# A change to a kernel

A Trainium2 kernel in raw Bass. Each change is traced through the code before it is run; then its result is given, and at the end why.

## The inputs

The reference program's inputs, by name, type and shape:

~~~text
x: float32 [8, 256, 256]
ctx_1024: float32 [8, 120, 256]
mask_BxSxS2_bk1: bool [8, 256, 120]
L0_xattn_Wq: float32 [256, 1024]
L0_xattn_bq: float32 [1024]
L0_xattn_Wk: float32 [256, 1024]
L0_xattn_bk: float32 [1024]
L0_xattn_Wv: float32 [256, 1024]
L0_xattn_bv: float32 [1024]
L0_xattn_Wo: float32 [1024, 256]
L0_xattn_bo: float32 [256]
L0_ffn_Wg: float32 [256, 8]
L0_ffn_W1: float32 [8, 256, 1024]
L0_ffn_b1: float32 [8, 1024]
L0_ffn_W2: float32 [8, 1024, 256]
L0_ffn_b2: float32 [8, 256]
L0_ffn_Ws1: float32 [256, 1024]
L0_ffn_bs1: float32 [1024]
L0_ffn_Ws2: float32 [1024, 256]
L0_ffn_bs2: float32 [256]
~~~

## The kernel

This version passes the check below. Parts that the changes do not touch are left out, as marked.

~~~python
import concourse.bass as bass
from concourse import mybir
from contextlib import ExitStack
F32 = mybir.dt.float32
F32R = mybir.dt.float32r
BF16 = mybir.dt.bfloat16
I32 = mybir.dt.int32
U32 = mybir.dt.uint32
U8 = mybir.dt.uint8
ALU = mybir.AluOpType
ACT = mybir.ActivationFunctionType
AX = mybir.AxisListType
def xattn_moe_kernel(nc, x, ctx_in, mask, wq, bq, wk, bk, wv, bv, wo, bo,
                     wg, w1, b1, w2, b2, ws1, bs1, ws2, bs2, out):
    B, S, C = x.shape
    SK = ctx_in.shape[1]
    HD = wq.shape[1]
    D = 64
    P = 128
    KC = C // P
    PAIRS = HD // P
    TILES = B * S // P
    GB = 2
    G = B // GB
    GT = TILES // G
    QT = S // P
    GW = GT * P
    N = G * PAIRS
# ... lines 29 to 31 left out
    NE = wg.shape[1]
    F = w1.shape[2]
    NF = F // P
    TE = TILES * NE
    NBLK = 2 * TILES + NE - 1
    NOBODY = B * S
    ROW = C + 9
    MASKED = -1e30
    U = 4
    XU = 6
    WCOLS = KC * HD
    HALF = HD // 2
    NBIAS = 3 * PAIRS + NF + NE * NF
    es = ExitStack()
    with es:
        def sem(name):
            return es.enter_context(nc.semaphore(name))
        def sb(name, shape, dt, stack=es):
            return stack.enter_context(nc.sbuf_tensor(name, shape, dt))
# ... lines 51 to 57 stand in the diff
        wq_lo, wq_hi = sb("wq_lo", [P, WCOLS], F32R, w), sb("wq_hi", [P, WCOLS], F32R, w)
        wo_lo, wo_hi = sb("wo_lo", [P, WCOLS], F32R, w), sb("wo_hi", [P, WCOLS], F32R, w)
        w.close()
        wv_raw, _wv = sb("wv_raw", [P, WCOLS], F32), sb("wv_rest", [P, WCOLS], F32)
        wk_raw, _wk = sb("wk_raw", [P, WCOLS], F32), sb("wk_rest", [P, WCOLS], F32)
        wq_raw, w1b1 = sb("wq_raw", [P, WCOLS], F32), sb("w1b1", [P, WCOLS], F32)
        wo_raw, w1b3 = sb("wo_raw", [P, WCOLS], F32), sb("w1b3", [P, WCOLS], F32)
        aT_hi = sb("aT_hi", [P, PAIRS, GW], F32R)
        aT_lo = sb("aT_lo", [P, PAIRS, GW], F32R)
        xT_hi = sb("xT_hi", [P, KC, GW], F32R)
        xT_lo = sb("xT_lo", [P, KC, GW], F32R)
        xg = sb("xg", [P, GT, C], F32)
        bias_t = sb("bias_t", [P, NBIAS], F32)
        brows = sb("brows", [NBIAS, P], F32)
        bo_bc = sb("bo_bc", [P, C], F32)
        bs2_bc = sb("bs2_bc", [P, C], F32)
        padrow = sb("padrow", [P, ROW], F32)
        startsi = sb("startsi", [P, NE], I32)
        ebi = sb("ebi", [P, 2, NBLK], I32)
        lg = sb("lg", [P, TILES, NE], F32)
# ... lines 78 to 86 left out
        epst = sb("epst", [P, GT], F32)
        nmax = sb("nmax", [P, 2, 2, GT], F32)
        ssum = sb("ssum", [P, 2, 2, GT], F32)
        rsum = sb("rsum", [P, 2, 2, GT], F32)
        below = sb("below", [P, P], BF16)
        onesb = sb("onesb", [P, P], BF16)
# ... lines 93 to 98 stand in the diff
        zg_lo = sb("zg_lo", [P, G - 1, KC, GW], F32R, z)
        a = ExitStack()
        ctxb = sb("ctxb", [SK, GB, C], F32, a)
        masku = sb("masku", [P, GT, SK], U8, a)
        maskb = sb("maskb", [P, GT, SK], BF16, a)
        cT_hi = sb("cT_hi", [P, KC, GB * SK], F32R, a)
        cT_lo = sb("cT_lo", [P, KC, GB * SK], F32R, a)
        vals = sb("vals", [SK, GB, HD], F32, a)
        qh = sb("qh", [P, 2, GW], F32, a)
        kh = sb("kh", [P, 2, GB * SK], F32, a)
        pT = sb("pT", [SK, 2, GT, P], F32, a)
# ... lines 110 to 115 stand in the diff
        xsT = sb("xsT", [P, 2, KC, P], F32, zm)
        yb = sb("yb", [P, 2, C], F32, zm)
        yw = sb("yw", [P, 2, C], F32, zm)
# ... lines 119 to 125 stand in the diff
        assign = sb("assign", [P, NE, TILES], BF16, am)
        inc = sb("inc", [P, NE, TILES], F32, am)
        pos = sb("pos", [P, NE, TILES], F32, am)
        falling = sb("falling", [P, NE], F32, am)
        blockno = sb("blockno", [P, NBLK], F32, am)
        cnti = sb("cnti", [P, NE], I32, am)
        blocks = sb("blocks", [P, NE], F32, am)
        ends = sb("ends", [P, NE], F32, am)
        starts = sb("starts", [P, NE], F32, am)
        cmpb = sb("cmpb", [P, NBLK, NE - 1], F32, am)
        ebf = sb("ebf", [P, NBLK], F32, am)
        place = sb("place", [P, 2, TILES], I32, am)
        nop = sb("nop", [P, 1], F32, am)
        am.close()
        zm.close()
        ps = ExitStack()
# ... lines 142 to 145 left out
        bank_t = [pb("bank_t0"), pb("bank_t1")]
        ps.close()
        bank_d = [bank_q, bank_k, bank_t[0], bank_t[1]]
        bank_h, bank_x, bank_y = bank_s, bank_o, bank_m
        names = """pad padded ve brow_in b_t biased bo_in bq_s xg_in mask_in ctx_in w_hi w_lo w_lo_pool wg_in wg_s bs2_in bs2_s const zeros iot
# ... lines 151 to 157 stand in the diff
        xs_in = [sem(f"xs_in{i}") for i in range(XU)]
        x_v = x.rearrange("b (t p) c -> p (b t) c", p=P)
        m_v = mask.rearrange("b (t p) k -> p (b t) k", p=P)
        ctx_v = ctx_in.rearrange("b k c -> k b c")
        out_f = out.rearrange("b s c -> (b s) c")
        out_v = out.rearrange("b (t p) c -> p (b t) c", p=P)
        rows_v = lambda w: w.rearrange("(k p) n -> p k n", p=P)
        halves = lambda t, h: t[:, :].rearrange("p (k n) -> p k n", k=KC)[:, :, h * HALF:(h + 1) * HALF]
        PIECES = []
        for name, h in (("k", 0), ("q", 0), ("v", 0), ("v", 1), ("q", 1), ("k", 1)):
            src, homes = {"q": (wq, (wq_raw, wq_lo, wq_hi)), "k": (wk, (wk_raw, wk_lo, wk_hi)), "v": (wv, (wv_raw, wv_lo, wv_hi))}[name]
            PIECES.append((rows_v(src)[:, :, h * HALF:(h + 1) * HALF],) + tuple(halves(t, h) for t in homes))
        PIECES.append((rows_v(wo),) + tuple(t[:, :].rearrange("p (k n) -> p k n", n=C) for t in (wo_raw, wo_lo, wo_hi)))
# ... lines 171 to 176 stand in the diff
        b1_all = bias_t[:, 3 * PAIRS + NF:].rearrange("p (e f) -> p e f", e=NE)
        def x_banks(g):
            return bank_q, bank_k if g else bank_o
        def zT(lo, g):
            if g == G - 1:
                return xT_lo if lo else xT_hi
            return (zg_lo if lo else zg_hi)[:, g, :, :]
        def three(o, st, mo, first, last):
            nc.tensor.matmul(o, st(0), mo(0), start=first, stop=False)
            nc.tensor.matmul(o, st(0), mo(1), start=False, stop=False)
            return nc.tensor.matmul(o, st(1), mo(0), start=False, stop=last)
# ... lines 188 to 193 left out
        POOL_LO = NF + NF // 2
# ... lines 195 to 199 left out
        at_assign, at_exp = [], []
        with nc.Block() as block:
            @block.sync
            def _(sp):
                def load_piece(i):
# ... lines 205 to 211 stand in the diff
                sp.dma_start(xg[:, :, :], x_v[:, 0:GT, :]).then_inc(s["xg_in"], 16)
                sp.dma_start(ctxb[:, :, :], ctx_v[:, 0:GB, :]).then_inc(s["ctx_in"], 16)
                for i in range(2):
                    load_piece(i)
# ... lines 216 to 222 stand in the diff
                    sp.wait_ge(s["xbo"], 2 * g)
# ... lines 224 to 240 stand in the diff
                    e = sp.value_load(ebi[0:1, 0, i:i + 1], min_val=0, max_val=NE - 1)
                    sp.dma_start(w1_home[i], w1[bass.ds(e, 1), :, :].rearrange("a (k p) n -> p (a k) n", p=P)).then_inc(w1_in[i], 16)
                store(1)
                sp.wait_ge(s["hp"], 3 * NF)
                sp.dma_start(b2_bc[:, :, :], b2.rearrange("(a e) c -> a e c", a=1).broadcast_to([P, NE, C])).then_inc(s["b2in"], 16)
                store(2)
# ... lines 247 to 257 stand in the diff
            def _(pool):
                pool.dma_start(bo_bc[:, :], bo.rearrange("(a n) -> a n", a=1).broadcast_to([P, C])).then_inc(s["bo_in"], 16)
                pool.dma_start(bs2_bc[:, :], bs2.rearrange("(a n) -> a n", a=1).broadcast_to([P, C])).then_inc(s["bs2_in"], 16)
                def rsqrt(stat):
                    pool.wait_ge(s["dv_ag"], stat * GT + GT)
# ... lines 263 to 265 left out
                def add_row(dst, src, row, done):
                    nc.gpsimd.tensor_tensor(dst, src, row[:, :].rearrange("p (a c) -> p a c", a=1).broadcast_to([P, 2, C]),
                                            ALU.add).then_inc(s[done], 1)
                def add_bo(g, h):
                    add_row(xall[:, g * GT + 2 * h:g * GT + 2 * h + 2, :], xg[:, 2 * h:2 * h + 2, :], bo_bc, "xbo")
# ... lines 271 to 274 left out
                def piece_lo(i, part=slice(None)):
                    pool.wait_ge(s["w_hi"], i + 1 + (part.start or 0) // 2)
                    raw, low, high = (v[:, part, :] for v in PIECES[i][1:])
                    nc.gpsimd.tensor_tensor(low, raw, high.bitcast(F32), ALU.subtract).then_inc(s["w_lo_pool"], 1)
                def scale(n):
                    for h in range(2):
                        pool.wait_ge(s["rc"], 2 * n + h + 1)
# ... lines 282 to 287 stand in the diff
                    nc.gpsimd.tensor_tensor(low[:, q], raw[:, q], high[:, q].bitcast(F32), ALU.subtract).then_inc(s[name + "_lo"], 1)
                nc.gpsimd.memset(mhalf[:, :], -0.5).then_inc(s["zeros"], 1)
                nc.gpsimd.memset(epst[:, :], EPS).then_inc(s["zeros"], 1)
                nc.gpsimd.memset(ident[:, :], 0.0).then_inc(s["zeros"], 1)
                nc.gpsimd.memset(identb[:, :], 0.0).then_inc(s["zeros"], 1)
# ... lines 293 to 299 left out
                pool.wait_ge(s["xg_in"], 16)
# ... lines 301 to 305 left out
                nc.gpsimd.iota(iotas[:, NE:NE + TILES], pattern=[[P, TILES]], base=0, channel_multiplier=1).then_inc(s["iot"], 1)
                nc.gpsimd.iota(iotas[:, NE + TILES:], pattern=[[1, NBLK]], base=0, channel_multiplier=0).then_inc(s["iot"], 1)
# ... lines 308 to 310 left out
                nc.gpsimd.memset(padrow[:, :], 0.0).then_inc(s["pad"], 1)
# ... lines 312 to 315 left out
                pool.wait_ge(s["pad"], 1)
                nc.gpsimd.memset(padrow[:, C:C + 1].bitcast(I32), NOBODY).then_inc(s["pad"], 1)
                for n in range(N):
                    g, p = n // PAIRS, n % PAIRS
                    scale(n)
                    if n in (1, 4, 5, 6):
                        c = (1, 4, 5, 6).index(n)
                        piece_lo(6, slice(2 * c, 2 * c + 2))
# ... lines 324 to 327 left out
                    if g + 1 < G and p in (2, 3):
                        pool.wait_ge(s["xg_in"], 16 * (g + 2))
                        add_bo(g + 1, p - 2)
                    if g + 1 < G and p == 4:
                        rsqrt(ln1_stat(g + 1))
                    if g and p in ((5, 6) if g + 1 < G else (3, 4)):
# ... lines 334 to 339 stand in the diff
                def hidden_lo(n):
                    pool.wait_ge(s["h_hi"], n + 1)
                    nc.gpsimd.tensor_tensor(hT_lo[:, n % NF, :], sh[:, n % 2, :], hT_hi[:, n % NF, :].bitcast(F32),
                                            ALU.subtract).then_inc(s["h_lo_pool"], 1)
                hidden_lo(0)
# ... lines 345 to 349 left out
                pool.wait_ge(s["placed"], 1)
                pool.wait_ge(s["padded"], 16)
                for t in range(TILES):
                    for c in range(2):
                        nc.gpsimd.indirect_dma_start(
                            out=slots, out_offset=bass.IndirectOffsetOnAxis(ap=place[:, c, t:t + 1].bitcast(U32), axis=0),
                            in_=xrows[:, t, :], in_offset=None).then_inc(s["scat"], 16)
                nc.gpsimd.memset(nop[:, :], 0.0).then_inc(s["nopped"], 1)
                last_token = pool.to_reg(B * S - 1)
                pool.wait_ge(s["outst"], 16 * G)
                for i in range(NBLK):
                    pool.wait_ge(s["yw_s"], i + 1)
                    if i:
                        pool.wait_ge(s["added"], 16 * i)
                    pool.wait_ge(s["nopped"], i + 1)
                    nc.gpsimd.tensor_tensor(nop[:, :], nop[:, :], nop[:, :], ALU.add).then_inc(s["nopped"], 1)
                    nc.gpsimd.indirect_dma_start(
                        out=out_f, out_offset=bass.IndirectOffsetOnAxis(ap=xs[:, i % XU, C:C + 1].bitcast(U32), axis=0),
                        in_=yw[:, i % 2, :], in_offset=None, bounds_check=last_token, oob_is_err=False,
                        compute_op=ALU.add).then_inc(s["added"], 16)
                pool.wait_ge(s["added"], 16 * NBLK)
            @block.vector
            def _(dve):
# ... lines 373 to 380 left out
                def normalize(tile, done, stat, dst, tiles=range(GT)):
                    dve.wait_ge(s["dv_rs"], stat + 1)
                    for t in tiles:
                        nc.vector.tensor_scalar(dst(t), tile(t), mv[:, t, 0:1], rstd[:, t:t + 1],
                                                ALU.subtract, ALU.mult).then_inc(s[done], 1)
                def piece_lo(i):
                    dve.wait_ge(s["w_hi"], i + 1)
                    _, raw, low, high = PIECES[i]
                    nc.vector.tensor_tensor(low, raw, high.bitcast(F32), ALU.subtract).then_inc(s["w_lo"], 1)
                def add_mask(g):
                    if g:
                        dve.wait_ge(s["sc"], g * PAIRS)
                    dve.wait_ge(s["mask_in"], 16 * (g + 1))
                    nc.vector.tensor_scalar(maskb[:, :, :], masku[:, :, :],
                                            MASKED, None, ALU.mult).then_inc(s["mb"], 1)
                def x_turned(g):
                    for k in range(KC):
                        dve.wait_ge(s["xt_hi"], g * KC + k + 1)
                        nc.vector.tensor_tensor(xT_lo[:, k, :], x_banks(g)[k][:, :], xT_hi[:, k, :].bitcast(F32),
                                                ALU.subtract).then_inc(s["xt_lo"], 1)
                def c_turned(g):
                    dve.wait_ge(s["ct_hi"], g + 1)
                    nc.vector.tensor_tensor(cT_lo[:, :, :].rearrange("p k n -> p (k n)"), bank_m[:, 0:KC * GB * SK],
                                            cT_hi[:, :, :].bitcast(F32).rearrange("p k n -> p (k n)"),
                                            ALU.subtract).then_inc(s["ct_lo"], 1)
                def values(g, h):
                    dve.wait_ge(s["vp"], 4 * g + 2 * h + 2)
                    nc.vector.tensor_copy(vals[:, 1, h * 512:(h + 1) * 512], (bank_m if g else bank_o, bank_t[1])[h][0:SK, :]).then_inc(s["v_dve"], 1)
                def k_out(n):
# ... lines 410 to 412 left out
                    nc.vector.tensor_scalar(kh[:, n % 2, :], bank_k[:, 0:GB * SK], bqk[:, 1, n % PAIRS:n % PAIRS + 1], None,
# ... lines 414 to 422 left out
                def pt_out(n):
                    for h in range(2):
                        dve.wait_ge(s["tp"], 2 * n + h + 1)
                        if n:
                            dve.wait_ge(s["pv"], n)
                        nc.vector.tensor_copy(pT[:, h, :, :].rearrange("p t q -> p (t q)"), bank_t[h][0:SK, :]).then_inc(s["pt"], 1)
                def a_lo(n):
                    dve.wait_ge(s["a_hi"], n + 1)
                    p = n % PAIRS
                    nc.vector.scalar_tensor_tensor(out=aT_lo[:, p, :], in0=bank_o[:, :], scalar=bqk[:, 2, p:p + 1],
                                                   in1=aT_hi[:, p, :].bitcast(F32), op0=ALU.add, op1=ALU.subtract).then_inc(s["a_lo"], 1)
                def residual(g, h):
                    dve.wait_ge(s["wo_d"], 2 * g + h + 1)
                    dve.wait_ge(s["xbo"], 2 * g + 2)
# ... lines 437 to 439 left out
                def z_lo(g, k, bank):
                    dve.wait_ge(s["z_hi"], g * KC + k + 1)
                    nc.vector.tensor_tensor(zT(1, g)[:, k, :], bank[:, :], zT(0, g)[:, k, :].bitcast(F32), ALU.subtract).then_inc(s["z_lo"], 1)
# ... lines 443 to 448 left out
                dve.wait_ge(s["xg_in"], 16)
# ... lines 450 to 460 left out
                for n in range(N):
# ... lines 462 to 491 left out
                    if n == 1:
                        dve.wait_ge(s["wg_in"], 17)
                        nc.vector.tensor_tensor(wg_lo[:, :, :], wg_raw[:, :, :], wg_hi[:, :, :].bitcast(F32), ALU.subtract).then_inc(s["wg_s"], 1)
# ... lines 495 to 503 left out
                    if g + 1 < G and p == 3:
                        dve.wait_ge(s["xg_in"], 16 * (g + 2))
# ... lines 506 to 509 left out
                    if g + 1 < G and p == 5:
                        dve.wait_ge(s["xbo"], 2 * (g + 2))
# ... lines 512 to 519 left out
                def link(ins):
                    steps[0] += 1
                    ins.then_inc(s["rdve"], 1)
                    dve.wait_ge(s["rdve"], steps[0])
                def over(v, n):
                    return v.rearrange("p (t a) -> p t a", a=1).broadcast_to([P, v.shape[1], n])
                dve.wait_ge(s["pv"], N)
                dve.wait_ge(s["iot"], 8)
                link(nc.vector.tensor_copy(falling[:, :], iotas[:, 0:NE]))
                link(nc.vector.tensor_copy(xrows[:, :, C].bitcast(I32), iotas[:, NE:NE + TILES]))
                link(nc.vector.tensor_copy(blockno[:, :], iotas[:, NE + TILES:]))
# ... lines 531 to 541 left out
                link(nc.vector.tensor_tensor(rt["d"][:, :, :], lg[:, :, :], over(rm["m"][:, :], NE), ALU.subtract))
                at_exp.append(steps[0])
                dve.wait_ge(s["rexp"], 1)
                link(nc.vector.tensor_reduce(rm["sum"][:, :], rt["p"][:, :, :], AX.X, ALU.add))
                link(nc.vector.reciprocal(rm["rs"][:, :], rm["sum"][:, :]))
                link(nc.vector.tensor_tensor(rt["p"][:, :, :], rt["p"][:, :, :], over(rm["rs"][:, :], NE), ALU.mult))
                fall = falling[:, :].rearrange("p (a e) -> p a e", a=1).broadcast_to([P, TILES, NE])
# ... lines 549 to 564 left out
                link(nc.vector.tensor_tensor(rm["w2"][:, :], rm["m2"][:, :], rm["rden"][:, :], ALU.mult))
                link(nc.vector.tensor_tensor(rt["eq"][:, :, :], rt["oh1"][:, :, :], over(rm["w1"][:, :], NE), ALU.mult))
                link(nc.vector.tensor_tensor(rt["tmp"][:, :, :], rt["oh2"][:, :, :], over(rm["w2"][:, :], NE), ALU.mult))
                link(nc.vector.tensor_tensor(xrows[:, :, C + 1:C + 1 + NE], rt["eq"][:, :, :], rt["tmp"][:, :, :], ALU.add))
                dve.wait_ge(s["rpre"], 1)
                pre = bank_m[:, 0:TE].rearrange("p (e t) -> p e t", t=TILES)
                tot = bank_m[:, TE:2 * TE].rearrange("p (e t) -> p e t", t=TILES)
                flat1 = lambda v: v.rearrange("p e t -> p (e t)")
                link(nc.vector.tensor_tensor_scan(flat1(inc[:, :, :]), flat1(reset[:, :, :]), bank_m[:, TE:2 * TE], 0.0, ALU.mult, ALU.add))
                link(nc.vector.tensor_scalar(cnti[:, :], inc[:, :, TILES - 1], float(P - 1), None, ALU.add))
# ... lines 575 to 577 left out
                link(nc.vector.tensor_tensor(starts[:, :], ends[:, :], blocks[:, :], ALU.subtract))
                link(nc.vector.tensor_tensor(pos[:, :, :], inc[:, :, :], tot, ALU.subtract))
                link(nc.vector.tensor_tensor(pos[:, :, :], pos[:, :, :], pre, ALU.add))
                link(nc.vector.scalar_tensor_tensor(out=pos[:, :, :], in0=over(starts[:, :], TILES), scalar=float(P),
# ... lines 582 to 587 left out
                nc.vector.tensor_copy(startsi[:, :], starts[:, :]).then_inc(s["placed"], 1)
                link(nc.vector.tensor_tensor(cmpb[:, :, :], over(blockno[:, :], NE - 1),
                                             starts[:, 1:NE].rearrange("p (a e) -> p a e", a=1).broadcast_to([P, NBLK, NE - 1]), ALU.is_ge))
                link(nc.vector.tensor_reduce(ebf[:, :], cmpb[:, :, :], AX.X, ALU.add))
                link(nc.vector.tensor_copy(ebi[:, 0, :], ebf[:, :]))
                dve.wait_ge(s["placed"], 1)
                nc.vector.tensor_scalar(ebi[:, 1, :], ebi[:, 0, :], 1, None, ALU.bitwise_and).then_inc(s["ebready"], 1)
                def shared_sum(g):
                    for t in range(GT):
                        dve.wait_ge(s["yp"], GT * g + t + 1)
# ... lines 598 to 600 left out
                        nc.vector.scalar_tensor_tensor(out=xa, in0=bank_d[t][:, 0:C], scalar=SHARED, in1=xa,
                                                       op0=ALU.mult, op1=ALU.add).then_inc(s["ysum"], 1)
                for g in range(G):
                    for f in range(NF):
                        n = g * NF + f
                        if n >= POOL_LO:
                            dve.wait_ge(s["h_hi"], n + 1)
                            nc.vector.tensor_tensor(hT_lo[:, f, :], sh[:, n % 2, :], hT_hi[:, f, :].bitcast(F32),
                                                    ALU.subtract).then_inc(s["h_lo_dve"], 1)
                        if g and f == (3 if g == 1 else 1):
                            shared_sum(g - 1)
                shared_sum(G - 1)
# ... lines 613 to 623 stand in the diff
                                            ALU.add).then_inc(s["yadd"], 1)
                    if i >= 2:
                        dve.wait_ge(s["added"], 16 * (i - 1))
                    dve.wait_ge(s["yadd"], i + 1)
# ... lines 628 to 634 stand in the diff
                row = 0
                for v in (bq, bk, bv, bs1):
                    r = v.rearrange("(a p) -> a p", p=P)
                    act.dma_start(brows[row:row + r.shape[0], :], r).then_inc(s["brow_in"], 16)
                    row += r.shape[0]
                act.dma_start(brows[row:, :], b1.rearrange("e (f p) -> (e f) p", p=P)).then_inc(s["brow_in"], 16)
                act.dma_start(wg_raw[:, :, :], wg.rearrange("(k p) n -> p k n", p=P)).then_inc(s["wg_in"], 16)
                def piece_hi(i, part=slice(None)):
                    act.wait_ge(wraw_in[i], 16)
                    nc.scalar.activation(PIECES[i][3][:, part, :], PIECES[i][1][:, part, :], ACT.Copy).then_inc(s["w_hi"], 1)
                def x_turned(g):
                    for k in range(KC):
                        act.wait_ge(s["xt"], g * KC + k + 1)
                        nc.scalar.activation(xT_hi[:, k, :], x_banks(g)[k][:, :], ACT.Copy).then_inc(s["xt_hi"], 1)
                def c_turned(g):
                    act.wait_ge(s["ct"], g + 1)
                    nc.scalar.activation(cT_hi[:, :, :], bank_m[:, 0:KC * GB * SK], ACT.Copy).then_inc(s["ct_hi"], 1)
                def values(g, h):
                    act.wait_ge(s["vp"], 4 * g + 2 * h + 1)
                    nc.scalar.activation(vals[:, 0, h * 512:(h + 1) * 512], (bank_m, bank_t[0])[h][0:SK, :], ACT.Copy).then_inc(s["v_act"], 1)
# ... lines 655 to 660 left out
                def exps(n):
                    for h in range(2):
# ... lines 663 to 665 left out
                        for t in range(GT):
                            st = (slice(None), n % 2, h, slice(t, t + 1))
                            last = nc.scalar.activation(pr[:, n % 2, h, t, :], bank_s[h][:, t * SK:(t + 1) * SK], ACT.Exp,
                                                        bias=nmax[st], accum_out=ssum[st])
                        last.then_inc(s["ex"], 1)
                def a_hi(n):
                    act.wait_ge(s["pv"], n + 1)
# ... lines 673 to 678 stand in the diff
                    nc.scalar.activation(lg[:, g * GT:(g + 1) * GT, :], bank_m[:, 0:GT * NE], ACT.Copy).then_inc(s["lgc"], 1)
                def shared_hi(name, raw, high, c):
                    act.wait_ge(s[name + "_in"], 16)
                    q = slice(c * 512, (c + 1) * 512)
                    nc.scalar.activation(high[:, q], raw[:, q], ACT.Copy).then_inc(s[name + "_hi"], 1)
# ... lines 684 to 688 left out
                nc.scalar.activation(bias_t[:, :], bank_s[1][:, 0:NBIAS], ACT.Copy).then_inc(s["biased"], 1)
# ... lines 690 to 693 left out
                for n in range(N):
# ... lines 695 to 707 left out
                    if n == 0:
# ... lines 709 to 712 left out
                        nc.scalar.activation(wg_hi[:, :, :], wg_raw[:, :, :], ACT.Copy).then_inc(s["wg_in"], 1)
                    if n in (1, 4, 5, 6):
                        c = (1, 4, 5, 6).index(n)
                        piece_hi(6, slice(2 * c, 2 * c + 2))
# ... lines 717 to 723 left out
                    if g + 1 == G and 2 <= p < 6:
                        shared_hi("ws1", wv_raw, wv_hi, p - 2)
                a_hi(N - 2)
                logits_out(G - 2)
                a_hi(N - 1)
                for c in range(4):
                    shared_hi("ws2", wk_raw, wk_hi, c)
                for n in range(G * NF):
                    f = n % NF
# ... lines 733 to 737 left out
                    nc.scalar.activation(hT_hi[:, f, :], sh[:, n % 2, :], ACT.Copy).then_inc(s["h_hi"], 1)
# ... lines 739 to 741 left out
                    if n == NF - 1:
                        act.wait_ge(s["rdve"], at_exp[0])
                        nc.scalar.activation(rt["p"][:, :, :], rt["d"][:, :, :], ACT.Exp).then_inc(s["rexp"], 1)
                act.wait_ge(s["ebready"], 1)
                def load(i):
                    if i >= XU:
                        act.wait_ge(s["added"], 16 * (i - XU + 1))
                    act.dma_start(xs[:, i % XU, :], slots[i * P:(i + 1) * P, :]).then_inc(xs_in[i % XU], 16)
                    e = act.value_load(ebi[0:1, 0, i:i + 1], min_val=0, max_val=NE - 1)
                    act.dma_start(w1_home[i % U], w1[bass.ds(e, 1), :, :].rearrange("a (k p) n -> p (a k) n", p=P)).then_inc(w1_in[i % U], 16)
                def silu(i):
                    act.wait_ge(s["b1_c"], i + 1)
                    for h in range(2):
                        act.wait_ge(s["g1"], 2 * i + h + 1)
                        for c in range(NF // 2):
                            f = h * NF // 2 + c
# ... lines 758 to 763 stand in the diff
                rows_t(0)
                silu(0)
                rows_t(1)
                for i in range(NBLK):
                    if i + 1 < NBLK:
                        silu(i + 1)
                    if i + 2 < NBLK:
                        rows_t(i + 2)
                    if i + 3 < NBLK:
                        load(i + 3)
            @block.tensor
            def _(pe):
                def turn_rows(g):
# ... lines 777 to 780 left out
                    for k in range(KC):
                        for t in range(GT):
                            src = xg[:, t, k * P:(k + 1) * P] if g else xrows[:, t, k * P:(k + 1) * P]
                            last = nc.tensor.transpose(x_banks(g)[k][:, t * P:(t + 1) * P], src, ident[:, :])
                        last.then_inc(s["xt"], 1)
                def turn_context(g):
                    pe.wait_ge(s["ctx_in"], 16 * (g + 1))
                    if g >= 2:
                        pe.wait_ge(s["lgc"], g - 1)
                    for k in range(KC):
                        for b in range(GB):
                            o = (k * GB + b) * SK
                            last = nc.tensor.transpose(bank_m[:, o:o + SK], ctxb[:, b, k * P:(k + 1) * P], ident[0:SK, 0:SK])
                    last.then_inc(s["ct"], 1)
# ... lines 795 to 797 left out
                def project_values(g, h, b):
# ... lines 799 to 804 left out
                    for k in range(KC):
                        last = three((bank_m if g or b == 0 else bank_o, bank_t[b])[h][0:SK, :],
                                     lambda lo: (cT_lo if lo else cT_hi)[:, k, b * SK:(b + 1) * SK],
                                     lambda lo: cols(wv_lo if lo else wv_hi, HD)[:, k, h * 512:(h + 1) * 512], k == 0, k == KC - 1)
                    last.then_inc(s["vp"], 1)
                def query(n):
# ... lines 811 to 817 left out
                    for k in range(KC):
                        if p == 0:
                            pe.wait_ge(s["xt_lo"], g * KC + k + 1)
                        last = three(bank_q[:, :], lambda lo: cols(wq_lo if lo else wq_hi, HD)[:, k, p * P:(p + 1) * P],
                                     lambda lo: (xT_lo if lo else xT_hi)[:, k, :], k == 0, k == KC - 1)
                    last.then_inc(s["qk_q"], 1)
                def key(n):
# ... lines 825 to 833 left out
                    for k in range(KC):
                        last = three(bank_k[:, 0:GB * SK], lambda lo: cols(wk_lo if lo else wk_hi, HD)[:, k, p * P:(p + 1) * P],
                                     lambda lo: (cT_lo if lo else cT_hi)[:, k, :], k == 0, k == KC - 1)
                    last.then_inc(s["qk_k"], 1)
# ... lines 838 to 840 left out
                def scores(n):
                    pe.wait_ge(s["q_s"], n + 1)
                    pe.wait_ge(s["k_s"], n + 1)
                    if n % PAIRS == 0:
                        pe.wait_ge(s["mb"], n // PAIRS + 1)
# ... lines 846 to 849 left out
                    for t in range(GT):
                        b = t // QT
                        for h in range(2):
                            r = slice(h * D, (h + 1) * D)
                            last = nc.tensor.matmul(bank_s[h][:, t * SK:(t + 1) * SK], qh[r, n % 2, t * P:(t + 1) * P],
                                                    kh[r, n % 2, b * SK:(b + 1) * SK], start=False, stop=t == GT - 1)
                    last.then_inc(s["sc"], 1)
                def transposes(n):
                    for h in range(2):
# ... lines 859 to 863 left out
                        for t in range(GT):
                            last = nc.tensor.transpose(bank_t[h][0:SK, t * P:(t + 1) * P], pr[:, n % 2, h, t, :], ident[:, :])
                        last.then_inc(s["tp"], 1)
                def attend(n):
# ... lines 868 to 876 left out
                    for b in range(GB):
                        for h in range(2):
                            c = (2 * p + h) * D
                            last = nc.tensor.matmul(bank_o[h * D:(h + 1) * D, b * S:(b + 1) * S], vals[:, b, c:c + D],
                                                    pT[:, h, b * QT:(b + 1) * QT, :], start=True, stop=True)
                    last.then_inc(s["pv"], 1)
                def project_out(g):
# ... lines 884 to 888 left out
                    for h in range(2):
                        for t in range(2):
                            for p in range(PAIRS):
# ... lines 892 to 894 left out
                                last = three((bank_m, bank_o)[h][:, t * C:(t + 1) * C], lambda lo: (aT_lo if lo else aT_hi)[:, p, q],
                                             lambda lo: cols(wo_lo if lo else wo_hi, C)[:, p, :], p == 0, p == PAIRS - 1)
                        last.then_inc(s["wo_d"], 1)
                def z_turn(g, k, bank):
# ... lines 899 to 901 left out
                    for t in range(GT):
                        last = nc.tensor.transpose(bank[:, t * P:(t + 1) * P], xrows[:, g * GT + t, k * P:(k + 1) * P], ident[:, :])
                    last.then_inc(s["ztp"], 1)
                def logits(g):
                    pe.wait_ge(s["z_lo"], g * KC + KC)
                    pe.wait_ge(s["wg_s"], 1)
                    for t in range(GT):
                        for k in range(KC):
                            last = three(bank_m[:, t * NE:(t + 1) * NE], lambda lo: zT(lo, g)[:, k, t * P:(t + 1) * P],
                                         lambda lo: (wg_lo if lo else wg_hi)[:, k, :], k == 0, k == KC - 1)
                    last.then_inc(s["lgt"], 1)
# ... lines 913 to 921 left out
                for n in range(N):
# ... lines 923 to 925 left out
                    if n == 0:
                        qk(1)
                        for h in range(2):
                            for b in range(GB):
# ... lines 930 to 950 left out
                    if p == 0 and g:
                        for b in range(GB):
# ... lines 953 to 955 left out
                transposes(N - 1)
                attend(N - 1)
                project_out(G - 1)
                def up(n):
                    g, f = n // NF, n % NF
                    if n >= 2:
                        pe.wait_ge(s["silu"], n - 1)
                    else:
                        pe.wait_ge(s["ex"], 2 * N)
                        pe.wait_ge(s["ws1_lo"], 4)
                    for k in range(KC):
                        last = three(bank_s[n % 2][:, :], lambda lo: cols(wv_lo if lo else wv_hi, F)[:, k, f * P:(f + 1) * P],
                                     lambda lo: zT(lo, g)[:, k, :], k == 0, k == KC - 1)
                    last.then_inc(s["hp"], 1)
                def down(g):
                    if g == 0:
                        pe.wait_ge(s["ws2_lo"], 4)
                        pe.wait_ge(s["z_lo"], G * KC)
                        pe.wait_ge(s["pt"], 2 * N)
                    for f in range(NF):
                        wait_h_lo(pe, g * NF + f)
                        for t in range(GT):
                            if g and f == 0:
                                pe.wait_ge(s["ysum"], GT * (g - 1) + t + 1)
                            last = three(bank_d[t][:, 0:C], lambda lo: (hT_lo if lo else hT_hi)[:, f, t * P:(t + 1) * P],
                                         lambda lo: cols(wk_lo if lo else wk_hi, C)[:, f, :], f == 0, f == NF - 1)
                            if f == NF - 1:
                                last.then_inc(s["yp"], 1)
                def prefix():
                    pe.wait_ge(s["iot"], 8)
                    pe.wait_ge(s["rdve"], at_assign[0])
                    a_ = assign[:, :, :].rearrange("p e t -> p (e t)")
                    nc.tensor.matmul(bank_m[:, 0:TE], below[:, :], a_, start=True, stop=True)
                    nc.tensor.matmul(bank_m[:, TE:2 * TE], onesb[:, :], a_, start=True, stop=True).then_inc(s["rpre"], 1)
                for n in range(G * NF):
# ... lines 991 to 994 left out
                    if n == 5:
                        pe.wait_ge(s["x2"], 2 * G)
                        logits(G - 1)
                    if n == NF + 1:
                        prefix()
# ... lines 1000 to 1006 stand in the diff
                        pe.wait_ge(s["xsT_c"], i)
                    for k in range(KC):
                        last = nc.tensor.transpose(bank_x[:, k * P:(k + 1) * P], xs[:, i % XU, k * P:(k + 1) * P], ident[:, :])
                    last.then_inc(s["xsT_p"], 1)
                def expert_up(i):
                    pe.wait_ge(w1_in[i % U], 16 * (i // U + 1))
                    pe.wait_ge(s["xsT_c"], i + 1)
                    for h in range(2):
                        if i:
                            pe.wait_ge(s["hsilu"], 2 * i)
                        else:
                            pe.wait_ge(s["silu"], G * NF)
                        for c in range(NF // 2):
                            f = h * NF // 2 + c
                            for k in range(KC):
                                last = nc.tensor.matmul(bank_h[h][:, c * P:(c + 1) * P], w1_home[i % U][:, k, f * P:(f + 1) * P],
                                                        xsT[:, i % 2, k, :], start=k == 0, stop=k == KC - 1)
                        last.then_inc(s["g1"], 1)
# ... lines 1025 to 1039 stand in the diff
                rows_t(1)
                for i in range(NBLK):
                    if i + 1 < NBLK:
                        expert_up(i + 1)
                    if i + 2 < NBLK:
                        rows_t(i + 2)
# ... lines 1046 to 1048 left out
def kernel(**inputs):
# ... lines 1050 to 1055 left out
    for name in _INS:
        a = _np.ascontiguousarray(inputs[name])
        arrays[f"in_{name}"] = a
        args.append(nc.dram_tensor(f"in_{name}", a.shape, _mybir.dt.from_np(a.dtype), kind="ExternalInput").ap())
    shape = inputs['x'].shape
    out = nc.dram_tensor("out_dram", shape, _mybir.dt.float32, kind="ExternalOutput").ap()
# ... lines 1062 to 1064 left out
~~~

## The check

Each version is built for the chip and then run in the instruction-level simulator with its race detector on. The run must end, and the outputs must be finite and agree with the reference within bounds. A version can fail by a data race, a semaphore race, a deadlock, NaN or inf, wrong values, a read of memory that it has not written, or a refusal by the build. The simulator fills memory that was never written with NaN and refuses most reads of bytes that still belong to an earlier tile. The race detector takes semaphore waits and drains, with what follows from them, as order. Queue order serves between TensorE's matmuls and transposes, except in the row-tile case below; on another engine it does not order a compute instruction's write after an earlier compute instruction's read, whatever the distance. It also counts as data races, when nothing orders them, two engines on one PSUM bank and 32-partition quadrant, reads included; two matmuls from different row tiles of one tiling mode into one bank and quadrant; and two Pool instructions in which different Q7 cores both read or both write the same 16 partitions, the cores being counted from each operand's start partition. A wait on an engine's compute instruction covers its earlier compute instructions. Most reads of SBUF or PSUM bytes last written under another tensor's name are refused, padding included.

## Change 1, to the kernel above

~~~diff
--- before.py
+++ after.py
@@ -51,7 +51,12 @@
         ident = sb("ident", [P, P], F32)
         identb = sb("identb", [P, P], BF16)
         xall = sb("xall", [P, TILES, C], F32)
-        xrows = sb("xrows", [P, TILES, ROW], F32)
+        r = ExitStack()
+        xrows = sb("xrows", [P, TILES, ROW], F32, r)
+        r.close()
+        hh_hi = sb("hh_hi", [P, 2, NF, P], F32R)
+        hh_lo = sb("hh_lo", [P, 2, NF, P], F32R)
+        _xr = sb("xrows_rest", [P, TILES * ROW - 4 * NF * P], F32)
         w = ExitStack()
         wv_lo, wv_hi = sb("wv_lo", [P, WCOLS], F32R, w), sb("wv_hi", [P, WCOLS], F32R, w)
         wk_lo, wk_hi = sb("wk_lo", [P, WCOLS], F32R, w), sb("wk_hi", [P, WCOLS], F32R, w)
@@ -93,6 +98,11 @@
         iotas = sb("iotas", [P, NE + TILES + NBLK], I32)
         ones8 = sb("ones8", [P, NE], F32)
         reset = sb("reset", [P, NE, TILES], F32)
+        CW = 512
+        NPIECES = NE * NF * C // CW
+        W2_AT = [{0: 0, 1: 0, 4: 0, 5: 0, 6: 0, 12: 2, 20: 2, 26: 2}.get(n, 0 if n > 27 else 2 if n % PAIRS in (0, 7) else 1) for n in range(N)]
+        assert sum(W2_AT) == NPIECES
+        w2s = nc.dram_tensor("w2s", (2 * NE * P, NF * C), F32, kind="Internal").ap()
         slots = nc.dram_tensor("slots", (NBLK * P, ROW), F32, kind="Internal").ap()
         z = ExitStack()
         zg_hi = sb("zg_hi", [P, G - 1, KC, GW], F32R, z)
@@ -110,6 +120,10 @@
         pr = sb("pr", [P, 2, 2, GT, SK], F32, a)
         a.close()
         z.close()
+        zs = ExitStack()
+        zs_front = sb("zs_front", [P, (2 * (G - 1) - 1) * KC * GW], F32, zs)
+        praw = sb("praw", [P, 2, CW], F32, zs)
+        zs.close()
         zm = ExitStack()
         hbT = sb("hbT", [P, 2, NF, P], F32, zm)
         b2_bc = sb("b2_bc", [P, NE, C], F32, zm)
@@ -119,7 +133,6 @@
         b1_col = sb("b1_col", [P, 2, NF], F32, zm)
         zrest = sb("zrest", [P, 2 * (G - 1) * KC * GW - 2 * NF * P - NE * C - 2 * KC * P - 4 * C - 2 * NF], F32, zm)
         am = ExitStack()
-        we2 = sb("we2", [P, 2, NF, C], F32, am)
         xs = sb("xs", [P, XU, ROW], F32, am)
         rt = {n: sb("rt_" + n, [P, TILES, NE], F32, am) for n in ("d", "p", "eq", "oh1", "oh2", "p2", "tmp")}
         rm = {n: sb("rm_" + n, [P, TILES], F32, am) for n in ("m", "sum", "rs", "m1", "t1", "m2", "t2", "den", "rden", "w1", "w2", "p1", "p2")}
@@ -151,7 +164,7 @@
                    ln1 xbo xt ct xt_hi xt_lo ct_hi ct_lo vp v_act v_dve mb qk_q qk_k q_s k_s
                    sc mx ex rc nrm tp pt pv a_hi a_lo wo_d x2 ln2 dv_st dv_ag dv_rs
                    ztp z_hi z_lo lgt lgc xb2 ws1_in ws2_in ws1_hi ws1_lo ws2_hi ws2_lo hp silu h_hi h_lo_pool h_lo_dve yp ysum outst
-                   rexp rdve rpre scat placed ebready b2in we_in we_ready xsT_p xsT_c g1 b1_c hsilu g2 yadd yw_s added nopped""".split()
+                   rexp rdve rpre scat placed ebready b2in we_in0 we_in1 we_ready xsT_p xsT_c g1 b1_c hsilu hh_hi_s hh_lo_s p_in0 p_in1 p_hi p_lo p_hi_out p_lo_out g2 yadd yw_s added nopped""".split()
         s = {n: sem(n) for n in names}
         wraw_in = [sem(f"wraw_in{i}") for i in range(7)]
         w1_in = [sem(f"w1_in{i}") for i in range(U)]
@@ -171,6 +184,10 @@
         cols = lambda t, n: t[:, :].rearrange("p (k n) -> p k n", n=n)
         w1_home = [t[:, :].rearrange("p (k f) -> p k f", k=KC) for t in (wq_raw, w1b1, wo_raw, w1b3)]
         hT_hi, hT_lo = aT_hi, aT_lo
+        w2_hi, w2_lo = (v[:, :, :].rearrange("p a n -> p (a n)").rearrange("p (r f c) -> p r f c", r=2, f=NF) for v in (aT_hi, aT_lo))
+        ph, pl = zg_hi[:, G - 2, :, :], zg_lo[:, G - 2, :, :]
+        NP = NF * C // CW
+        w2_cols = lambda half, c: w2s[(half * NE + c // NP) * P:(half * NE + c // NP + 1) * P, c % NP * CW:(c % NP + 1) * CW]
         sh = xg[:, :, :].rearrange("p t c -> p (t c)").rearrange("p (r n) -> p r n", r=2)
         bqk = bias_t[:, 0:3 * PAIRS].rearrange("p (i a) -> p i a", i=3)
         bs1c = bias_t[:, 3 * PAIRS:3 * PAIRS + NF]
@@ -205,7 +222,20 @@
                     src, raw, _, _ = PIECES[i]
                     sp.dma_start(raw, src).then_inc(wraw_in[i], 16)
                 def load_expert(e):
-                    sp.dma_start(we2[:, e % 2, :, :], w2[e].rearrange("(k p) n -> p k n", p=P)).then_inc(s["we_in"], 16)
+                    for half, home in enumerate((w2_hi, w2_lo)):
+                        sp.dma_start(home[:, e % 2, :, :].bitcast(F32), w2s[(half * NE + e) * P:(half * NE + e + 1) * P, :]
+                                     .rearrange("p (f c) -> p f c", f=NF)).then_inc(s[("we_in0", "we_in1")[e % 2]], 16)
+                def load_raw(c):
+                    if c >= 2:
+                        sp.wait_ge(s["p_lo_out"], 16 * (c - 1))
+                    q = CW // C * (c % NP)
+                    sp.dma_start(praw[:, c % 2, :].rearrange("p (k n) -> p k n", n=C),
+                                 w2[c // NP].rearrange("(k p) n -> p k n", p=P)[:, q:q + CW // C, :]).then_inc(s[("p_in0", "p_in1")[c % 2]], 16)
+                def store_halves(c):
+                    sp.wait_ge(s["p_hi"], c + 1)
+                    sp.dma_start(w2_cols(0, c), ph[:, c % 2, :].bitcast(F32)).then_inc(s["p_hi_out"], 16)
+                    sp.wait_ge(s["p_lo"], c + 1)
+                    sp.dma_start(w2_cols(1, c), pl[:, c % 2, :].bitcast(F32)).then_inc(s["p_lo_out"], 16)
                 def store(g):
                     sp.wait_ge(s["ysum"], GT * (g + 1))
                     sp.dma_start(out_v[:, g * GT:(g + 1) * GT, :], xall[:, g * GT:(g + 1) * GT, :]).then_inc(s["outst"], 16)
@@ -216,7 +246,7 @@
                 sp.dma_start(masku[:, :, :], m_v[:, 0:GT, :]).then_inc(s["mask_in"], 16)
                 for i in range(2, 7):
                     load_piece(i)
-                for g in range(1, G):
+                def next_group(g):
                     sp.wait_ge(s["mb"], g)
                     sp.dma_start(masku[:, :, :], m_v[:, g * GT:(g + 1) * GT, :]).then_inc(s["mask_in"], 16)
                     sp.wait_ge(s["xt"], g * KC)
@@ -224,17 +254,24 @@
                     sp.dma_start(xg[:, :, :], x_v[:, g * GT:(g + 1) * GT, :]).then_inc(s["xg_in"], 16)
                     sp.wait_ge(s["ct"], g)
                     sp.dma_start(ctxb[:, :, :], ctx_v[:, g * GB:(g + 1) * GB, :]).then_inc(s["ctx_in"], 16)
-                    if g == 1:
-                        sp.wait_ge(s["pad"], 2)
-                        sp.dma_start(slots.rearrange("(b p) n -> p b n", p=P), padrow[:, :].rearrange("p (a n) -> p a n", a=1)
-                                     .broadcast_to([P, NBLK, ROW])).then_inc(s["padded"], 16)
-                sp.wait_ge(s["vp"], 4 * G)
-                sp.dma_start(cols(wv_raw, F), rows_v(ws1)).then_inc(s["ws1_in"], 16)
+                next_group(1)
+                for c in range(2):
+                    load_raw(c)
+                sp.wait_ge(s["pad"], 2)
+                sp.dma_start(slots.rearrange("(b p) n -> p b n", p=P), padrow[:, :].rearrange("p (a n) -> p a n", a=1)
+                             .broadcast_to([P, NBLK, ROW])).then_inc(s["padded"], 16)
+                for n in range(N):
+                    for c in range(sum(W2_AT[:n]), sum(W2_AT[:n + 1])):
+                        store_halves(c)
+                        if c + 2 < NPIECES:
+                            load_raw(c + 2)
+                    if n % PAIRS == PAIRS - 1 and n // PAIRS + 2 < G:
+                        next_group(n // PAIRS + 2)
+                    if n == N - PAIRS:
+                        sp.wait_ge(s["vp"], 4 * G)
+                        sp.dma_start(cols(wv_raw, F), rows_v(ws1)).then_inc(s["ws1_in"], 16)
                 sp.wait_ge(s["qk_k"], N)
                 sp.dma_start(cols(wk_raw, C), rows_v(ws2)).then_inc(s["ws2_in"], 16)
-                sp.wait_ge(s["pv"], N)
-                for e in range(2):
-                    load_expert(e)
                 store(0)
                 sp.wait_ge(s["ebready"], 1)
                 for i in range(3):
@@ -247,11 +284,17 @@
                 sp.wait_ge(s["scat"], 2 * TILES * 16)
                 for i in range(3):
                     sp.dma_start(xs[:, i, :], slots[i * P:(i + 1) * P, :]).then_inc(xs_in[i], 16)
+                sp.wait_ge(s["yp"], G * GT)
+                sp.wait_ge(s["p_hi_out"], 16 * NPIECES)
+                sp.wait_ge(s["p_lo_out"], 16 * NPIECES)
+                for e in range(2):
+                    load_expert(e)
                 store(3)
-                for e in range(2, NE):
-                    sp.wait_ge(s["g2"], 1 + sp.value_load(startsi[0:1, e - 1:e], min_val=0, max_val=NBLK))
-                    load_expert(e)
-                    sp.wait_ge(s["we_in"], 16 * (e + 1))
+                for e in range(NE):
+                    if e >= 2:
+                        sp.wait_ge(s["g2"], 1 + sp.value_load(startsi[0:1, e - 1:e], min_val=0, max_val=NBLK))
+                        load_expert(e)
+                    sp.wait_ge(s[("we_in0", "we_in1")[e % 2]], 32 * (e // 2 + 1))
                     sp.sem_inc(s["we_ready"], 1)
                 sp.wait_ge(s["outst"], 16 * G)
             @block.gpsimd
@@ -282,6 +325,13 @@
                         pt = pr[:, n % 2, h, :, :]
                         nc.gpsimd.tensor_tensor(pt, pt, rsum[:, n % 2, h, :].rearrange("p (t a) -> p t a", a=1).broadcast_to([P, GT, SK]),
                                                 ALU.mult).then_inc(s["nrm"], 1)
+                def split_piece(c):
+                    pool.wait_ge(s[("p_in0", "p_in1")[c % 2]], 16 * (c // 2 + 1))
+                    if c >= 2:
+                        pool.wait_ge(s["p_hi_out"], 16 * (c - 1))
+                    nc.gpsimd.tensor_copy(ph[:, c % 2, :], praw[:, c % 2, :]).then_inc(s["p_hi"], 1)
+                    pool.wait_ge(s["p_hi"], c + 1)
+                    nc.gpsimd.tensor_tensor(pl[:, c % 2, :], praw[:, c % 2, :], ph[:, c % 2, :].bitcast(F32), ALU.subtract).then_inc(s["p_lo"], 1)
                 def shared_lo(name, raw, low, high, c):
                     pool.wait_ge(s[name + "_hi"], c + 1)
                     q = slice(c * 512, (c + 1) * 512)
@@ -334,6 +384,8 @@
                         add_bs2(g - 1, p - (5 if g + 1 < G else 3))
                     if g + 1 == G and 2 <= p < 6:
                         shared_lo("ws1", wv_raw, wv_lo, wv_hi, p - 2)
+                    for c in range(sum(W2_AT[:n]), sum(W2_AT[:n + 1])):
+                        split_piece(c)
                 for c in range(4):
                     shared_lo("ws2", wk_raw, wk_lo, wk_hi, c)
                 rsqrt(ln2_stat(G - 1))
@@ -613,11 +665,20 @@
                 def bias(i):
                     e = dve.value_load(ebi[0:1, 0, i:i + 1], min_val=0, max_val=NE - 1)
                     nc.vector.tensor_copy(b1_col[:, i % 2, :], b1_all[:, bass.ds(e, 1), :].rearrange("p a f -> p (a f)")).then_inc(s["b1_c"], 1)
+                def inner_lo(i):
+                    for h in range(2):
+                        q = slice(h * NF // 2, (h + 1) * NF // 2)
+                        dve.wait_ge(s["hh_hi_s"], 2 * i + h + 1)
+                        nc.vector.tensor_tensor(hh_lo[:, i % 2, q, :], hbT[:, i % 2, q, :], hh_hi[:, i % 2, q, :].bitcast(F32),
+                                                ALU.subtract).then_inc(s["hh_lo_s"], 1)
                 dve.wait_ge(s["ebready"], 1)
                 bias(0)
                 bias(1)
+                inner_lo(0)
                 dve.wait_ge(s["b2in"], 16)
                 for i in range(NBLK):
+                    if i + 1 < NBLK:
+                        inner_lo(i + 1)
                     e = dve.value_load(ebi[0:1, 0, i:i + 1], min_val=0, max_val=NE - 1)
                     dve.wait_ge(s["g2"], i + 1)
                     nc.vector.tensor_tensor(yb[:, i % 2, :], bank_y[:, 0:C], b2_bc[:, bass.ds(e, 1), :].rearrange("p a c -> p (a c)"),
@@ -628,7 +689,6 @@
                     nc.vector.tensor_scalar(yw[:, i % 2, :], yb[:, i % 2, :], xs[:, i % XU, bass.ds(e + (C + 1), 1)], None,
                                             ALU.mult).then_inc(s["yw_s"], 1)
                     if i + 2 < NBLK:
-                        dve.wait_ge(s["hsilu"], 2 * (i + 1))
                         bias(i + 2)
             @block.scalar
             def _(act):
@@ -673,6 +733,9 @@
                     nc.scalar.activation(aT_hi[:, n % PAIRS, :], bank_o[:, :], ACT.Identity, bias=bqk[:, 2, n % PAIRS:n % PAIRS + 1]).then_inc(s["a_hi"], 1)
                 def z_hi(g, k, bank):
                     act.wait_ge(s["ztp"], g * KC + k + 1)
+                    if g == G - 2:
+                        act.wait_ge(s["p_hi_out"], 16 * NPIECES)
+                        act.wait_ge(s["p_lo_out"], 16 * NPIECES)
                     nc.scalar.activation(zT(0, g)[:, k, :], bank[:, :], ACT.Copy).then_inc(s["z_hi"], 1)
                 def logits_out(g):
                     act.wait_ge(s["lgt"], g + 1)
@@ -758,6 +821,9 @@
                             last = nc.scalar.activation(hbT[:, i % 2, f, :], bank_h[h][:, c * P:(c + 1) * P], ACT.Silu,
                                                         bias=b1_col[:, i % 2, f:f + 1])
                         last.then_inc(s["hsilu"], 1)
+                        act.wait_ge(s["hsilu"], 2 * i + h + 1)
+                        q = slice(h * NF // 2, (h + 1) * NF // 2)
+                        nc.scalar.activation(hh_hi[:, i % 2, q, :], hbT[:, i % 2, q, :], ACT.Copy).then_inc(s["hh_hi_s"], 1)
                 def rows_t(i):
                     act.wait_ge(s["xsT_p"], i + 1)
                     nc.scalar.activation(xsT[:, i % 2, :, :], bank_x[:, 0:KC * P], ACT.Copy).then_inc(s["xsT_c"], 1)
@@ -1000,7 +1066,6 @@
                     if n % NF == NF - 1:
                         down(n // NF)
                 pe.wait_ge(s["ebready"], 1)
-                pe.sem_inc(s["we_ready"], 2)
                 def rows_t(i):
                     pe.wait_ge(xs_in[i % XU], 16 * (i // XU + 1))
                     if i:
@@ -1025,15 +1090,13 @@
                 def expert_down(i):
                     e = pe.value_load(ebi[0:1, 0, i:i + 1], min_val=0, max_val=NE - 1)
                     slot = pe.value_load(ebi[0:1, 1, i:i + 1], min_val=0, max_val=1)
-                    pe.wait_ge(s["hsilu"], 2 * (i + 1))
-                    if i == 0:
-                        pe.wait_ge(s["we_in"], 32)
+                    pe.wait_ge(s["hh_lo_s"], 2 * (i + 1))
                     pe.wait_ge(s["we_ready"], e + 1)
                     if i:
                         pe.wait_ge(s["yadd"], i)
                     for f in range(NF):
-                        last = nc.tensor.matmul(bank_y[:, 0:C], hbT[:, i % 2, f, :], we2[:, bass.ds(slot, 1), f, :].rearrange("p a c -> p (a c)"),
-                                                start=f == 0, stop=f == NF - 1)
+                        last = three(bank_y[:, 0:C], lambda lo: (hh_lo if lo else hh_hi)[:, i % 2, f, :],
+                                     lambda lo: (w2_lo if lo else w2_hi)[:, bass.ds(slot, 1), f, :].rearrange("p a c -> p (a c)"), f == 0, f == NF - 1)
                     last.then_inc(s["g2"], 1)
                 rows_t(0)
                 expert_up(0)
~~~

### Trace

1. The hunks in order.
 - `xrows` moves to a closed stack `r`. `hh_hi`, `hh_lo` and `xrows_rest` take its bytes.
 - `CW`, `NPIECES`, `W2_AT` and DRAM `w2s` are new.
 - `zs_front` and `praw` overlay the `z` region.
 - `we2` leaves `am`.
 - Semaphores: `we_in` becomes `we_in0/1`. New ones are `hh_hi_s hh_lo_s p_in0 p_in1 p_hi p_lo p_hi_out p_lo_out`.
 - Views `w2_hi/w2_lo` (on `aT`) and `ph/pl` (on `zg` group G-2).
 - SP: `load_expert`, `load_raw`, `store_halves`, a reordered group loop, a later expert load.
 - Pool: `split_piece`.
 - DVE: `inner_lo`, one `hsilu` wait removed.
 - ACT: waits in `z_hi`, a copy in `silu`.
 - PE: `we_ready` increment removed; `expert_down` uses `three`.

2. Shapes. `x_banks` gives two banks, so KC=2 and C=256. HD=1024, so PAIRS=8. From GT=4 and G=4: TILES=16, N=32. NE=8, NF=8, ROW=265. `xrows` is 4240 words and the two `hh` tensors are 4096, so the rest is 144: exact. `aT_hi` is 8*512=4096 words and `w2_hi` needs 2*8*256=4096: exact.

3. Does `W2_AT` sum to NPIECES = 8*8*256/512 = 32? The dict entries 12, 20 and 26 give 6. n = 7, 8, 15, 16, 23, 24 give 12. The 14 others below 28 give 1 each. The sum is 32, so the assert holds.

4. Where does `praw` lie? `zg_hi` and `zg_lo` are 3072 words each. `zs_front` is 5*1024=5120 words, so `praw` covers 5120 to 6144, which is `zg_lo[:, 2]`, that is `pl`. The low half is therefore computed in place. The copy into `ph` reads `praw`; after `pool.wait_ge(s["p_hi"], c + 1)` the subtract reads `praw` and writes `pl` at the same addresses, element for element. The store reads under `zg_lo`, the last writer's name. The next load rewrites under `praw` after `p_lo_out`. Names agree on every trip.

5. Are the `hh` tensors written while the scatter still reads `xrows`? `silu(0)` needs `g1`, which needs `expert_up(0)`, `xsT_c` and `xs_in[0]`. SP issues that load after `sp.wait_ge(s["scat"], 2 * TILES * 16)`. All scatters have landed by then, and `hh` is written whole before it is read.

6. Reuse of `hh_hi[:, i % 2]` and `hbT`: `silu(i)` waits `g1` of `expert_up(i)`, which PE issues after `expert_down(i-2)`. That in turn waited `hh_lo_s` 2(i-1), so the DVE and ACT readers of block i-2 are covered. `bias(i + 2)` rewrites `b1_col[:, i % 2]`; `inner_lo(i)` has already waited `hh_hi_s` 2i+2, which covers the ACT reads of block i, so the removed `hsilu` wait is replaced. No cycle appears: PE runs `expert_up(i+1)` before `expert_down(i)`, and `bias(i+1)` is done one trip earlier.

7. Expert loads. `w2_hi/w2_lo` overwrite `hT` after `yp` reaches 16, when the last `down` has read it. `we_in0` receives two DMAs per expert and is waited at 32 in total; the same slot's next load comes only after that wait. For e=2, the load follows the waits for e=0 only if the loop order holds: e=0 waits 32, e=1 waits 32, then e=2 loads and waits 64. Closed. `we_ready` now comes from SP alone, one per expert, which matches `e + 1`.

8. Removing `we2` moves `xs`, `rt` and the rest onto `ctxb`, `cT`, `vals` and similar tensors. The DVE writers come after `dve.wait_ge(s["pv"], N)`, which follows the PE's last reads of those. `xs` loads come later still. Closed.

9. `p_in0/p_in1`: pieces 0 and 1 are loaded together, but on separate semaphores. Piece 2's load waits `p_lo_out` 16, after piece 0 was split. Each wait has one candidate DMA.

10. `p_lo_out`: SP issues the low store of piece c, then `load_raw(c + 2)` waits `16 * (c + 1)`. Only one low store is outstanding at that wait. The tail, pieces 30 and 31, is waited only as the total 512. Closed.

11. `p_hi_out`: can two high stores be outstanding at Pool's partial wait? Take `split_piece(2)`, which waits `p_hi_out` ≥ 16, meant for high store 0. SP's order is: `p_hi` ≥ 1, high store 0, `p_lo` ≥ 1, low store 0, `load_raw(2)` after `p_lo_out` ≥ 16, then `p_hi` ≥ 2, high store 1. Low store 0 landing says nothing of high store 0. Pool's `p_hi` = 2 comes from `split_piece(1)`, where `if c >= 2` skips any wait on `p_hi_out`. So high store 1 can be issued with high store 0 unfinished.

12. Both stores then increment `p_hi_out` while Pool waits for 16. The Trainium skill (DMA page) states that a DMA's 16 increments come from engines finishing independently, that completion is not FIFO per issuing engine, and that two in-flight DMAs sharing one semaphore can fill a partial count early. Eight increments of each store would release Pool to overwrite `ph[:, 0, :]` while store 0 still reads it.

13. Does another line close it? Middle trip c=12: the wait is 176 for stores 0 to 10. Store 11 is issued after `p_hi` ≥ 12, given by `split_piece(11)`, which waited only 160 (stores 0 to 9). Store 10 stays open beside store 11. Last trip c=31: wait 480 for stores 0 to 29; store 30 may be in flight with 29. SP itself waits on `p_hi_out` only at 512, after the loop. Nothing orders consecutive high stores, so the pattern holds on all 30 waits.

14. `z_hi` for G-2 waits the totals of both stores before overwriting `ph`, and `z_lo` follows `z_hi`, so `pl` is covered as well. At which n that runs on ACT stands in left-out lines. Pieces end at n=27, and no cycle is shown.

15. Weighing. Layout, names, slot reuse and expert flow close. The remaining fault is the partial wait on `p_hi_out`, which increments of two unordered DMAs can meet. It arises at the third piece, and the data race on `ph` is only its consequence. The forecast is a semaphore race; the doubt is whether the detector orders two DMAs of one queue.

Verdict before the run: it fails with a semaphore race (chance of passing: 21 in 100).

### Result

The version passed the check. It also gave the right result on a Trainium2 chip.

## Why change 1 passed

A near version deadlocked:

~~~text
DeadlockException: Deadlock detected!
simulate(): machine quiescent with 27 timeline(s) still parked — deadlock:
  core 0 I-1277: parked on SemWait { wait: SyncWait { sync_type: semaphore, id: 108, ant_name: Some("xg_in"), wait_mode: sem_ge_imm, wait_value: Some(32), wait_reg: None }, receive_overhead_ns: 7 }
  core 0 I-4136: parked on SemWait { wait: SyncWait { sync_type: semaphore, id: 138, ant_name: Some("mx"), wait_mode: sem_ge_imm, wait_value: Some(9), wait_reg: None }, receive_overhead_ns: 8 }
[cut]
~~~

From that version to this one (the hunks that bear on the fault; 5 others are left out):

~~~diff
--- before.py
+++ after.py
@@ -247,6 +247,18 @@
                 for i in range(2, 7):
                     load_piece(i)
+                def next_group(g):
+                    sp.wait_ge(s["mb"], g)
+                    sp.dma_start(masku[:, :, :], m_v[:, g * GT:(g + 1) * GT, :]).then_inc(s["mask_in"], 16)
+                    sp.wait_ge(s["xt"], g * KC)
+                    sp.wait_ge(s["xbo"], 2 * g)
+                    sp.dma_start(xg[:, :, :], x_v[:, g * GT:(g + 1) * GT, :]).then_inc(s["xg_in"], 16)
+                    sp.wait_ge(s["ct"], g)
+                    sp.dma_start(ctxb[:, :, :], ctx_v[:, g * GB:(g + 1) * GB, :]).then_inc(s["ctx_in"], 16)
+                next_group(1)
                 for c in range(2):
                     load_raw(c)
+                sp.wait_ge(s["pad"], 2)
+                sp.dma_start(slots.rearrange("(b p) n -> p b n", p=P), padrow[:, :].rearrange("p (a n) -> p a n", a=1)
+                             .broadcast_to([P, NBLK, ROW])).then_inc(s["padded"], 16)
                 for n in range(N):
                     for c in range(sum(W2_AT[:n]), sum(W2_AT[:n + 1])):
@@ -254,19 +266,9 @@
                         if c + 2 < NPIECES:
                             load_raw(c + 2)
-                    g = (n + 1) // PAIRS
-                    if n % PAIRS == PAIRS - 1 and g < G:
-                        sp.wait_ge(s["mb"], g)
-                        sp.dma_start(masku[:, :, :], m_v[:, g * GT:(g + 1) * GT, :]).then_inc(s["mask_in"], 16)
-                        sp.wait_ge(s["xt"], g * KC)
-                        sp.wait_ge(s["xbo"], 2 * g)
-                        sp.dma_start(xg[:, :, :], x_v[:, g * GT:(g + 1) * GT, :]).then_inc(s["xg_in"], 16)
-                        sp.wait_ge(s["ct"], g)
-                        sp.dma_start(ctxb[:, :, :], ctx_v[:, g * GB:(g + 1) * GB, :]).then_inc(s["ctx_in"], 16)
-                        if g == 1:
-                            sp.wait_ge(s["pad"], 2)
-                            sp.dma_start(slots.rearrange("(b p) n -> p b n", p=P), padrow[:, :].rearrange("p (a n) -> p a n", a=1)
-                                         .broadcast_to([P, NBLK, ROW])).then_inc(s["padded"], 16)
-                sp.wait_ge(s["vp"], 4 * G)
-                sp.dma_start(cols(wv_raw, F), rows_v(ws1)).then_inc(s["ws1_in"], 16)
+                    if n % PAIRS == PAIRS - 1 and n // PAIRS + 2 < G:
+                        next_group(n // PAIRS + 2)
+                    if n == N - PAIRS:
+                        sp.wait_ge(s["vp"], 4 * G)
+                        sp.dma_start(cols(wv_raw, F), rows_v(ws1)).then_inc(s["ws1_in"], 16)
                 sp.wait_ge(s["qk_k"], N)
                 sp.dma_start(cols(wk_raw, C), rows_v(ws2)).then_inc(s["ws2_in"], 16)
~~~

Two places could have broken.

**Deadlock.** Pool at n=2 runs `pool.wait_ge(s["xg_in"], 16 * (g + 2))`, which is 32, before that trip's `split_piece(0)`. SP's `store_halves(0)` waits `p_hi` ≥ 1. The near version loaded group 1's `xg` only once its loop reached n=7, after `store_halves` of pieces 0 to 3. SP waited for Pool and Pool for SP. The message shows I-1277 parked on `xg_in` at 32. It does not name the engine: likely Pool, or DVE, which has the same wait at p=3. Here `next_group(1)` stands before the loop, and each later group is loaded a group ahead: `next_group(2)` after n=7, with Pool needing 48 at n=10.

The `ws1` load also moved from after the loop to n=24. At n=26 Pool's `shared_lo` precedes its two pieces, so the old place held a second cycle (not run).

**Semaphore.** `p_hi_out` is safe because `load_raw(c)` first waits `p_lo_out` ≥ `16 * (c - 1)`, and high store c-1 is issued only later. Both stores of a piece have 128 rows, so each uses all 16 engines. The DMA page states that an increment is a strongly ordered write landing after every earlier write from that engine. Low store c-2 complete therefore means high store c-2 complete, count included.

The trace in hindsight. Step 11 went wrong at "Low store 0 landing says nothing of high store 0". It was assumed from the rule that completion is not FIFO per issuing engine, which the DMA page illustrates with a later k = 1 DMA after a k = 16 one. The shapes were not compared: `w2_cols(0, c)` and `w2_cols(1, c)` are both 128 by 512, so both run on 16 engines, and the same page's strongly ordered increment closes the case.

Steps 12, 13 and 15 inherit the error. At c=12, `load_raw(12)` waited `p_lo_out` ≥ 176, so high store 10 was finished before high store 11 was issued. "Nothing orders consecutive high stores" is false. The second fault ranked in step 15, the race on `ph`, is likewise absent from the passing version.

No step ran SP's reordered loop against Pool's `xg_in` wait, the riskiest ordering. Step 14's "no cycle is shown" looked only at `z_hi`.

To carry over. When a DMA queue's waits are interleaved with another engine's work, check that each load that engine needs is issued before the queue waits on that engine's later output. Before calling a shared DMA semaphore racy, check whether a wait on a later DMA of the same queue over the same engines already covers the earlier one.
